# A change to a kernel

A Trainium2 kernel in Tile for eight cores. Each change is traced through the code before it is run; then its result is given, and at the end why.

## The inputs

From the reference program:

~~~python
kernel_name = 'mk_decoder_postln_d1_seqx_r4_542f23'
~~~

The reference program's inputs, by name, type and shape, before any split over the cores:

~~~text
x: bfloat16 [8, 512, 256]
ctx_1024: bfloat16 [8, 512, 256]
L0_attn_Wqkv: bfloat16 [256, 768]
L0_attn_Wout: bfloat16 [256, 256]
L0_xattn_w_q: bfloat16 [256, 256]
L0_xattn_b_q: bfloat16 [256]
L0_xattn_w_k: bfloat16 [256, 256]
L0_xattn_b_k: bfloat16 [256]
L0_xattn_w_v: bfloat16 [256, 256]
L0_xattn_b_v: bfloat16 [256]
L0_xattn_w_o: bfloat16 [256, 256]
L0_xattn_b_o: bfloat16 [256]
L0_ffn_gate_w: bfloat16 [8, 256]
L0_ffn_we_gate: bfloat16 [8, 256, 256]
L0_ffn_we_up: bfloat16 [8, 256, 256]
L0_ffn_we_down: bfloat16 [8, 256, 256]
L0_ffn_ws_gate: bfloat16 [512, 256]
L0_ffn_ws_up: bfloat16 [512, 256]
L0_ffn_ws_down: bfloat16 [256, 512]
~~~

## The kernel

This version passes the check below.

~~~python
import numpy as np
import ml_dtypes
import concourse.bass as bass
from concourse import mybir
BF = mybir.dt.bfloat16
F32 = mybir.dt.float32
U32 = mybir.dt.uint32
ALU = mybir.AluOpType
ACTF = mybir.ActivationFunctionType
AX = mybir.AxisListType
T = 512
D = 256
H = 16
HD = 16
E = 8
LIMIT = 60.0
CAP = 1280
NB = 4
EPS = 1e-5
def input_shard_spec():
    s = ("core_a", "core_b", "hbm")
    return {
        "x": (s, None, None),
        "ctx_1024": (s, None, None),
        "L0_ffn_we_gate": (s, None, None),
        "L0_ffn_we_up": (s, None, None),
        "L0_ffn_we_down": (s, None, None),
    }
def _consts():
    bf = ml_dtypes.bfloat16
    inv_freq = 1.0 / 10000.0 ** (np.arange(0, HD, 2, dtype=np.float32) / HD)
    freqs = np.arange(T, dtype=np.float32)[:, None] * inv_freq[None, :]
    emb = np.concatenate([freqs, freqs], -1)
    cos = np.tile(np.cos(emb).T, (8, 1))
    sin = np.tile(np.sin(emb).T, (8, 1))
    p = np.arange(128)
    hm = (p[:, None] // HD == np.arange(8)[None, :])
    ident = np.eye(128)
    upper = (p[:, None] < p[None, :])
    mask = np.repeat((p[:, None] % 64 // HD == np.arange(4)[None, :])[:, :, None], 128, 2).reshape(128, 512)
    cb = np.concatenate([ident, upper, np.ones((128, 128)), hm, cos, sin, mask], 1).astype(bf)
    iota = np.tile(np.arange(8, dtype=np.float32), (128, 1))
    cf = np.concatenate([np.eye(128), iota, hm], 1).astype(np.float32)
    r = np.arange(8)
    prior = np.tile((r[None, :] < r[:, None]).astype(np.float32)[:, None, :], (1, 128, 1))
    return cb, cf, prior
class K:
    def evac(self, nc):
        return nc.scalar.copy if self.tail else nc.vector.tensor_copy
def load_all(k, tc, ins):
    nc = tc.nc
    cb, cf, prior = _consts()
    k.cb_d = nc.inline_tensor(cb, name="cst_bf")
    k.cf_d = nc.inline_tensor(cf, name="cst_f32")
    k.prior_d = nc.inline_tensor(prior, name="cst_prior")
    p = k.pers
    k.x = p.tile([128, 4, D], BF, name="x")
    k.ctx = p.tile([128, 4, D], BF, name="ctx")
    k.ci = p.tile([128, 392], BF, name="ci")
    k.cs = p.tile([128, 1024], BF, name="cs")
    k.mask = p.tile([128, 4, 128], BF, name="mask")
    k.cf = p.tile([128, 144], F32, name="cf")
    k.prior = p.tile([128, 8], F32, name="prior")
    k.wk_ = p.tile([128, 2, D], BF, name="wk_")
    k.wq_ = p.tile([128, 2, D], BF, name="wq_")
    k.wv_ = p.tile([128, 2, D], BF, name="wv_")
    k.wout = p.tile([128, 2, D], BF, name="wout")
    k.xw = p.tile([128, 4, 2, D], BF, name="xw")
    k.bq = p.tile([128, 2], BF, name="bq")
    k.bvo = p.tile([128, 2, D], BF, name="bvo")
    nc.gpsimd.memset(k.bvo[:], 0.0)
    k.gw = p.tile([8, D], BF, name="gw")
    k.wn = p.tile([128, 3, 2, D], BF, name="wn")
    k.wsn = p.tile([128, 2, 4, D], BF, name="wsn")
    k.wsd = p.tile([128, 2, 2, D], BF, name="wsd")
    k.ident, k.upper, k.ones, k.hmb = k.ci[:, 0:128], k.ci[:, 128:256], k.ci[:, 256:384], k.ci[:, 384:392]
    k.cos, k.sin = k.cs[:, 0:512], k.cs[:, 512:1024]
    k.identf, k.iota8, k.hm = k.cf[:, 0:128], k.cf[:, 128:136], k.cf[:, 136:144]
    r2 = lambda a: a.rearrange("(n p) d -> p n d", p=128)
    W = ins["L0_attn_Wqkv"]
    nc.sync.dma_start(out=k.ci[:], in_=k.cb_d[:, 0:392])
    nc.sync.dma_start(out=k.x[:], in_=r2(ins["x"][0]))
    nc.sync.dma_start(out=k.wq_[:], in_=r2(W[:, 0:256]))
    nc.sync.dma_start(out=k.wk_[:], in_=r2(W[:, 256:512]))
    nc.sync.dma_start(out=k.cs[:], in_=k.cb_d[:, 392:1416])
    nc.sync.dma_start(out=k.mask[:], in_=k.cb_d[:, 1416:1928].rearrange("p (h t) -> p h t", h=4))
    nc.sync.dma_start(out=k.cf[:], in_=k.cf_d[:, :])
    nc.sync.dma_start(out=k.wv_[:], in_=r2(W[:, 512:768]))
    for i, n in enumerate(("gate", "up", "down")):
        nc.sync.dma_start(out=k.wn[:, i], in_=r2(ins["L0_ffn_we_" + n][0]))
    nc.sync.dma_start(out=k.wout[:], in_=r2(ins["L0_attn_Wout"]))
    nc.sync.dma_start(out=k.ctx[:], in_=r2(ins["ctx_1024"][0]))
    for i, n in enumerate(("q", "k", "v", "o")):
        nc.sync.dma_start(out=k.xw[:, i], in_=r2(ins["L0_xattn_w_" + n]))
    with nc.allow_non_contiguous_dma(reason="small bias column load"):
        nc.sync.dma_start(out=k.bq[:], in_=ins["L0_xattn_b_q"].rearrange("(n p) -> p n", p=128))
    nc.sync.dma_start(out=k.bvo[0:1, 0], in_=ins["L0_xattn_b_v"].rearrange("(o d) -> o d", o=1))
    nc.sync.dma_start(out=k.bvo[0:1, 1], in_=ins["L0_xattn_b_o"].rearrange("(o d) -> o d", o=1))
    nc.sync.dma_start(out=k.gw[:], in_=ins["L0_ffn_gate_w"][:, :])
    for i, n in enumerate(("gate", "up")):
        nc.sync.dma_start(out=k.wsn[:, i], in_=r2(ins["L0_ffn_ws_" + n]))
    nc.sync.dma_start(out=k.wsd[:], in_=ins["L0_ffn_ws_down"][:, :].rearrange("(n p) (c i) -> p n c i", p=128, c=2))
    pid = nc.sync.partition_id()
    nc.sync.dma_start(out=k.prior[:], in_=k.prior_d[bass.ds(pid, 1), :, :].rearrange("o p r -> p (o r)"))
def transpose_to(k, nc, dst, srcs, evac):
    ps = k.pm.tile([128, len(srcs), 128], BF, name="tp", tag="m")
    for i, s in enumerate(srcs):
        nc.tensor.transpose(ps[:, i], s, k.ident)
    evac(dst, ps[:])
def keep_warm(k, tc, n, pool, w, r):
    nc = tc.nc
    if pool is k.ps:
        o = pool.tile([128, 1024], F32, name="warm_s", tag="s")
    else:
        o = pool.tile([128, H, HD + 1], F32, name="warm_v", tag="pv")[:].rearrange("p h c -> p (h c)")
    c = r.shape[-1]
    for _ in range(n):
        nc.tensor.matmul(o[:, 0:c], lhsT=w, rhs=r, start=True, stop=True)
def input_T(k, tc, dst, src, evs):
    nc = tc.nc
    for d in range(2):
        transpose_to(k, nc, dst[:, d].rearrange("p (n t) -> p n t", t=128),
                     [src[:, n, d * 128:(d + 1) * 128] for n in range(4)], evs[d])
def rotated(k, tc, w, name, eng):
    r = k.pers.tile([128, 2, D], BF, name=name)
    sv = w[:].rearrange("p n (i two) -> p n i two", two=2)
    dv = r[:].rearrange("p n (i two) -> p n i two", two=2)
    eng.tensor_scalar(dv[:, :, :, 0], sv[:, :, :, 1], -1.0, 1.0, ALU.mult, ALU.mult)
    eng.tensor_copy(dv[:, :, :, 1], sv[:, :, :, 0])
    return r
def self_k(k, tc, t, tok):
    nc = tc.nc
    c = slice(t * 128, (t + 1) * 128)
    n = tok.stop - tok.start
    ps = k.pm.tile([128, n], F32, name="qp", tag="m")
    pr = k.pm.tile([128, n], F32, name="qr", tag="m")
    for d in range(2):
        nc.tensor.matmul(ps[:], lhsT=k.wk_[:, d, c], rhs=k.xT[:, d, tok], start=(d == 0), stop=(d == 1))
    for d in range(2):
        nc.tensor.matmul(pr[:], lhsT=k.wkr[:, d, c], rhs=k.xT[:, d, tok], start=(d == 0), stop=(d == 1))
    a = k.wk.tile([128, n], BF, name=f"ra{n}")
    b = k.wk.tile([128, n], BF, name=f"rb{n}")
    nc.vector.tensor_tensor(a[:], ps[:], k.cos[:, tok], ALU.mult)
    nc.vector.tensor_tensor(b[:], pr[:], k.sin[:, tok], ALU.mult)
    nc.vector.tensor_tensor(k.sK[:, t, tok], a[:], b[:], ALU.add)
def mask_q(k, tc, q, qm, ts=(0, 1)):
    for t in ts:
        tc.nc.vector.tensor_tensor(qm[:, t], q[:, t].unsqueeze(1).to_broadcast([128, 4, 128]), k.mask[:], ALU.mult)
def self_q_part(k, tc, b, q, qm, ts):
    nc = tc.nc
    tok = slice(b * 128, (b + 1) * 128)
    n = len(ts)
    ps = k.pm.tile([128, 2, n, 128], F32, name="sq", tag="m")
    for i, w in enumerate((k.wq_, k.wqr)):
        for j, t in enumerate(ts):
            for d in range(2):
                nc.tensor.matmul(ps[:, i, j], lhsT=w[:, d, t * 128:(t + 1) * 128], rhs=k.xT[:, d, tok], start=(d == 0), stop=(d == 1))
    a = k.wk.tile([128, n, 128], BF, name=f"qa{n}")
    c = k.wk.tile([128, n, 128], BF, name=f"qb{n}")
    nc.vector.tensor_tensor(a[:], ps[:, 0], k.cos[:, tok].unsqueeze(1).to_broadcast([128, n, 128]), ALU.mult)
    nc.vector.tensor_tensor(c[:], ps[:, 1], k.sin[:, tok].unsqueeze(1).to_broadcast([128, n, 128]), ALU.mult)
    nc.vector.tensor_tensor(q[:, ts[0]:ts[-1] + 1], a[:], c[:], ALU.add)
    mask_q(k, tc, q, qm, ts)
def self_q(k, tc, b):
    q = k.qp.tile([128, 2, 128], BF, name="q")
    qm = k.qp.tile([128, 2, 4, 128], BF, name="qm")
    self_q_part(k, tc, b, q, qm, (0, 1))
    return q, qm
def vproj_half(k, tc, va, half, srcT, w, bias, ev):
    nc = tc.nc
    ps = k.pm.tile([128, 2, D], F32, name="vps", tag="m")
    for j in range(2):
        n = half * 2 + j
        for d in range(2):
            nc.tensor.matmul(ps[:, j], lhsT=srcT[:, d, n * 128:(n + 1) * 128], rhs=w(d), start=(d == 0), stop=(d == 1 and bias is None))
        if bias is not None:
            nc.tensor.matmul(ps[:, j], lhsT=k.ones, rhs=bias, start=False, stop=True)
    ev(va[:, half * 2:half * 2 + 2, :, 0:HD], ps[:].rearrange("p j (h c) -> p j h c", c=HD))
def cross_w(k, tc, i, ev):
    transpose_to(k, tc.nc, k.xwT[:, i].rearrange("p a (b c) -> p (a b) c", c=128),
                 [k.xw[:, i, b, a * 128:(a + 1) * 128] for a in range(2) for b in range(2)], ev)
def cross_k(k, tc, t, ev):
    nc = tc.nc
    ps = k.pm.tile([128, T], F32, name="xk", tag="m")
    for d in range(2):
        nc.tensor.matmul(ps[:], lhsT=k.xwT[:, 1, d, t * 128:(t + 1) * 128], rhs=k.cT[:, d], start=(d == 0), stop=(d == 1))
    ev(k.xK[:, t], ps[:])
def cross_q(k, tc, x1T):
    nc = tc.nc
    ps = k.pm.tile([128, 2, 128], F32, name="xq", tag="m")
    for t in range(2):
        for d in range(2):
            nc.tensor.matmul(ps[:, t], lhsT=k.xwT[:, 0, d, t * 128:(t + 1) * 128], rhs=x1T[:, d], start=(d == 0), stop=(d == 1))
    q = k.qp.tile([128, 2, 128], BF, name="xq_")
    nc.vector.tensor_tensor(q[:], ps[:], k.bqf[:].unsqueeze(2).to_broadcast([128, 2, 128]), ALU.add)
    qm = k.qp.tile([128, 2, 4, 128], BF, name="xqm", bufs=3)
    mask_q(k, tc, q, qm)
    return q, qm
def gate_w(k, tc):
    nc = tc.nc
    ps = k.pm.tile([128, 2, 8], BF, name="gps", tag="m")
    for d in range(2):
        nc.tensor.transpose(ps[:, d], k.gw[:, d * 128:(d + 1) * 128], k.ident[0:8, 0:8])
    nc.vector.tensor_copy(k.gwT[:], ps[:])
def shared_w(k, tc, e, m):
    nc = tc.nc
    blk = (lambda a, b: k.wsn[:, m, e * 2 + b, a * 128:(a + 1) * 128]) if m < 2 else (
        lambda a, b: k.wsd[:, b, e, a * 128:(a + 1) * 128])
    ev = nc.vector.tensor_copy if m < 2 else (lambda o, i: nc.vector.tensor_scalar(o, i, 0.5, None, ALU.mult))
    transpose_to(k, nc, k.wsT[:, e, m].rearrange("p a (b c) -> p (a b) c", c=128),
                 [blk(a, b) for a in range(2) for b in range(2)], ev)
def weight(k, e, m, a):
    if e >= 8:
        return k.wsT[:, e - 8, m, a]
    o = (m * 2 + a) * D
    return k.wT[:, e, o:o + D]
def norms(k, tc, src, n, dst):
    nc = tc.nc
    sq = k.wk.tile([128, 2, n * 128], BF, name=f"nsq{n}")
    nc.gpsimd.tensor_tensor(sq[:], src, src, ALU.mult)
    yield 0.0, 6
    ps = k.pm.tile([128, 16, n], F32, name="nps", tag="m")
    for t in range(2):
        for j in range(n):
            nc.tensor.matmul(ps[:, t * 8:(t + 1) * 8, j], lhsT=sq[:, t, j * 128:(j + 1) * 128], rhs=k.hmb, start=True, stop=True)
    nc.vector.tensor_reduce(dst, ps[:], AX.X, ALU.max)
    yield 0.05 * n, 0
def bound(k, tc):
    nc = tc.nc
    nq = k.sm.tile([128, 2, 2, 16], F32, name="nq")
    nc.vector.tensor_reduce(nq[:, 0], k.nq[:].rearrange("p f b h -> p f h b"), AX.X, ALU.max)
    nc.vector.tensor_copy(nq[:, 1], k.nk[:])
    yield 0.0, 1
    ps = k.pm.tile([32, 2, 128], F32, name="bps", tag="m")
    for i in range(2):
        nc.tensor.transpose(ps[:, i], nq[:, i].rearrange("p f h -> p (f h)"), k.identf)
    mx = k.sm.tile([32, 2], F32, name="bmx")
    nc.vector.tensor_reduce(mx[:], ps[:], AX.X, ALU.max)
    pr = k.sm.tile([32, 1], F32, name="bpr")
    nc.vector.tensor_tensor(pr[:], mx[:, 0:1], mx[:, 1:2], ALU.mult)
    nc.vector.tensor_scalar(k.safe[:], pr[:], (4.0 * LIMIT) ** 2, None, ALU.is_le)
    yield 0.3, 0
class Phase:
    def __init__(self, k, tc, Km, VA, q):
        self.k, self.tc, self.Km, self.VA, self.q = k, tc, Km, VA, q
        self.s, self.pt, self.pv = {}, {}, {}
    def qk(self, b, u):
        k, nc = self.k, self.tc.nc
        t, kt = u // 4, u % 4
        s = k.ps.tile([128, 2, 4, 128], F32, name="s", tag="s")
        for g in range(2):
            r = slice(64 * g, 64 * g + 64)
            nc.tensor.matmul(s[:, g].rearrange("p h q -> p (h q)"), lhsT=self.Km[r, t, kt * 128:(kt + 1) * 128],
                             rhs=self.q[b][r, t].rearrange("p h q -> p (h q)"), start=True, stop=True, tile_position=(64 * g, 0))
        self.s[b, u] = s
    def exp(self, b, u):
        k, nc = self.k, self.tc.nc
        pt = k.pp.tile([128, 2, 4, 128], BF, name="pt")
        nc.scalar.activation(pt[:], self.s.pop((b, u))[:], ACTF.Exp, scale=0.25)
        self.pt[b, u] = pt
    def idle(self, b, n):
        k, nc = self.k, self.tc.nc
        for _ in range(n):
            nc.tensor.matmul(self.pv[b][:, 0:8].rearrange("p h c -> p (h c)"), lhsT=k.wz[:, 0:128], rhs=k.wz[:, 0:8 * (HD + 1)], start=False, stop=False)
    def av(self, b, u):
        k, nc = self.k, self.tc.nc
        if u == 0:
            self.pv[b] = k.pv.tile([128, H, HD + 1], F32, name="pv", tag="pv")
        pt, t, kt = self.pt.pop((b, u)), u // 4, u % 4
        for hh in range(8):
            h = t * 8 + hh
            nc.tensor.matmul(self.pv[b][:, h], lhsT=pt[:, hh // 4, hh % 4], rhs=self.VA[:, kt, h], start=(u + hh == 0), stop=(u == 7 and hh == 7))
def normalise(k, tc, pv):
    nc = tc.nc
    rc = k.sm.tile([128, H], F32, name="rc")
    nc.vector.reciprocal(rc[:], pv[:, :, HD])
    att = k.wk.tile([128, D], BF, name="att")
    nc.vector.tensor_tensor(att[:].rearrange("p (h c) -> p h c", c=HD), pv[:, :, 0:HD],
                            rc[:].unsqueeze(2).to_broadcast([128, H, HD]), ALU.mult)
    return att
def safe_attention(k, tc, qm, Km, VA):
    nc = tc.nc
    pv = k.pv.tile([128, H, HD + 1], F32, name="pv", tag="pv")
    for h in range(H):
        s = k.pm.tile([128, T], F32, name="fs", tag="m")
        g = h // 4 % 2
        r = slice(64 * g, 64 * g + 64)
        nc.tensor.matmul(s[:], lhsT=qm[r, h // 8, h % 4], rhs=Km[r, h // 8], start=True, stop=True, tile_position=(64 * g, 0))
        mx = k.sm.tile([128, 1], F32, name="fmx")
        nc.vector.tensor_reduce(mx[:], s[:], AX.X, ALU.max)
        nc.vector.tensor_scalar(mx[:], mx[:], -0.25, None, ALU.mult)
        pr = k.wk.tile([128, 4, 128], BF, name="fp")
        nc.scalar.activation(pr[:].rearrange("p n t -> p (n t)"), s[:], ACTF.Exp, bias=mx[:], scale=0.25)
        pt = k.wk.tile([128, 4, 128], BF, name="fpt")
        transpose_to(k, nc, pt[:], [pr[:, n] for n in range(4)], nc.vector.tensor_copy)
        for kt in range(4):
            nc.tensor.matmul(pv[:, h], lhsT=pt[:, kt], rhs=VA[:, kt, h], start=(kt == 0), stop=(kt == 3))
    return normalise(k, tc, pv)
def layernorm(k, tc, h, out, rs=None):
    nc = tc.nc
    st = k.sm.tile([128, 6], F32, name="st")
    mv = k.sm.tile([128, 2], F32, name="mv")
    nc.vector.bn_stats(st[:], h)
    nc.vector.bn_aggr(mv[:], st[:])
    ve = k.sm.tile([128, 1], F32, name="ve")
    nc.vector.tensor_scalar(ve[:], mv[:, 1:2], EPS, None, ALU.add)
    if rs is None:
        rs = k.sm.tile([128, 1], F32, name="rs")[:]
    nc.gpsimd.tensor_tensor(rs, ve[:], k.mhalf[:], ALU.pow)
    yield 0.0, 3
    nc.vector.tensor_scalar(out, h, mv[:, 0:1], rs, ALU.subtract, ALU.mult)
def post_attn(k, tc, att, w, resid, bias, x1):
    nc = tc.nc
    aT = k.wk.tile([128, 2, 128], BF, name="aT")
    ps = k.pm.tile([128, 2, 128], BF, name="atp", tag="m")
    for d in range(2):
        nc.tensor.transpose(ps[:, d], att[:, d * 128:(d + 1) * 128], k.ident)
    k.evac(nc)(aT[:], ps[:])
    yield 0.15, 1
    po = k.pm.tile([128, D], F32, name="po", tag="m")
    h = k.wk.tile([128, D], F32, name="hres", bufs=3)
    if bias is not None:
        nc.tensor.matmul(po[:], lhsT=k.ones, rhs=bias, start=True, stop=False)
    for d in range(2):
        nc.tensor.matmul(po[:], lhsT=aT[:, d], rhs=w(d), start=(d == 0 and bias is None), stop=(d == 1))
    nc.vector.tensor_tensor(h[:], po[:], resid, ALU.add)
    yield 0.3, 0
    yield from layernorm(k, tc, h[:], x1)
def transpose_f32(k, tc, x1, dsts):
    nc = tc.nc
    ps = k.pm.tile([128, 2, 128], F32, name="xtp", tag="m")
    for d in range(2):
        nc.tensor.transpose(ps[:, d], x1[:, d * 128:(d + 1) * 128], k.identf)
    k.evac(nc)(dsts[0], ps[:])
    for o in dsts[1:]:
        nc.gpsimd.tensor_copy(o, dsts[0])
def route(k, tc, b, x2Tf):
    nc = tc.nc
    lp = k.pm.tile([128, 8], F32, name="lp", tag="m")
    for d in range(2):
        nc.tensor.matmul(lp[:], lhsT=x2Tf[:, d], rhs=k.gwT[:, d], start=(d == 0), stop=(d == 1))
    mx = k.sm.tile([128, 8], F32, name="mx")
    ix = k.sm.tile([128, 8], U32, name="ix")
    nc.vector.max(mx[:], lp[:])
    nc.vector.max_index(ix[:], mx[:], lp[:])
    nc.vector.tensor_tensor(k.sel[:, b], k.iota8.unsqueeze(1).to_broadcast([128, 2, 8]), ix[:, 0:2].unsqueeze(2).to_broadcast([128, 2, 8]), ALU.is_equal)
    return mx
def route_w(k, tc, b, mx):
    nc = tc.nc
    ex = k.sm.tile([128, 8], F32, name="ex")
    nc.vector.tensor_scalar(ex[:], mx[:], mx[:, 0:1], None, ALU.subtract)
    nc.scalar.activation(ex[:], ex[:], ACTF.Tanh, scale=0.5)
    yield 0.1, 1
    z = k.sm.tile([128, 1], F32, name="z")
    om = k.sm.tile([128, 8], F32, name="om")
    nc.vector.tensor_scalar(om[:], ex[:], -1.0, 1.0, ALU.mult, ALU.add)
    nc.vector.reciprocal(om[:], om[:])
    nc.vector.scalar_tensor_tensor(ex[:], ex[:], 1.0, om[:], ALU.add, ALU.mult, accum_out=z[:])
    den = k.sm.tile([128, 1], F32, name="den")
    nc.vector.scalar_tensor_tensor(den[:], z[:], 1e-20, ex[:, 1:2], ALU.mult, ALU.add)
    nc.vector.tensor_tensor(den[:], den[:], ex[:, 0:1], ALU.add)
    nc.vector.reciprocal(den[:], den[:])
    w = k.sm.tile([128, 2], F32, name="w")
    nc.vector.tensor_scalar(w[:], ex[:, 0:2], den[:], 0.5, ALU.mult, ALU.mult)
    w1 = k.sm.tile([128, 8], F32, name="w1")
    nc.vector.tensor_scalar(w1[:], k.sel[:, b, 1], w[:, 1:2], None, ALU.mult)
    nc.vector.scalar_tensor_tensor(k.wts[:, b], k.sel[:, b, 0], w[:, 0:1], w1[:], ALU.mult, ALU.add)
def count_send(k, tc, cc, every, sem):
    nc = tc.nc
    cp = k.pm.tile([128, 9], F32, name="cp", tag="m")
    for m in range(4):
        for j in range(2):
            nc.tensor.matmul(cp[:, 0:8], lhsT=k.ones, rhs=k.sel[:, m, j], start=(m + j == 0), stop=(m + j == 4))
    nc.tensor.matmul(cp[:, 8:9], lhsT=k.ones[0:32, :], rhs=k.safe[:], start=True, stop=True)
    cnt = k.sm.tile([128, 9], F32, name="cnt")
    nc.vector.tensor_copy(cnt[:], cp[:])
    inc = cc.remote_dma_broadcast_einops(every[:], cnt[:], remote_sem=sem, repeat="R p f -> S p R f")
    cc.wait_inc(sem, inc, acquire=[every[:]])
def local_pos(k, tc):
    nc = tc.nc
    cl = k.pm.tile([128, 4, 8], F32, name="cl", tag="m")
    for n in range(4):
        for m in range(n + 1):
            for j in range(2):
                nc.tensor.matmul(cl[:, n], lhsT=k.upper if m == n else k.ones, rhs=k.sel[:, m, j], start=(m + j == 0), stop=(m == n and j == 1))
    loc = k.sm.tile([128, 4, 8], F32, name="loc")
    nc.vector.tensor_copy(loc[:], cl[:])
    return loc
def capacity(k, tc, every, loc, comb):
    nc = tc.nc
    m = k.sm.tile([128, 8, 8], F32, name="cm")
    nc.vector.tensor_tensor(m[:], every[:, :, 0:8], k.prior[:].unsqueeze(2).to_broadcast([128, 8, 8]), ALU.mult)
    off = k.sm.tile([128, 8], F32, name="off")
    nc.vector.tensor_reduce(off[:], m[:].rearrange("p r e -> p e r"), AX.X, ALU.add)
    pos = k.sm.tile([128, 4, 8], F32, name="pos")
    nc.vector.tensor_tensor(pos[:], loc[:], off[:].unsqueeze(1).to_broadcast([128, 4, 8]), ALU.add)
    nc.vector.scalar_tensor_tensor(comb[:], pos[:], float(CAP), k.wts[:], ALU.is_lt, ALU.mult)
PAIRS = ((8, 9), (0, 1), (2, 3), (4, 5), (6, 7))
def moe_pair(k, tc, b, n, x2T, x2, y0, eo):
    yield from moe_stages(k, tc, b, n, x2T, x2, y0, eo)
    k.pairs[b] += 1
def moe_stages(k, tc, b, n, x2T, x2, y0, eo):
    nc = tc.nc
    pr = PAIRS[n]
    act = k.ap.tile([128, 2, 2, 128], BF, name="act")
    s = k.wk.tile([128, 2, 2, 128], F32, name="sil", bufs=3)
    s2 = k.wk.tile([128, 2, 2, 128], BF, name="sil2")
    f = lambda a: a.rearrange("p j i t -> p (j i t)")
    u = None
    def up(m, ps):
        for j, e in enumerate(pr):
            for it in range(2):
                for d in range(2):
                    nc.tensor.matmul(ps[:, j, it], lhsT=weight(k, e, m, d)[:, it * 128:(it + 1) * 128], rhs=x2T[:, d], start=(d == 0), stop=(d == 1))
    if k.tail:
        gu = k.ps.tile([128, 2, 2, 2, 128], F32, name="gu", tag="s")
        g, u = gu[:, 0], gu[:, 1]
    else:
        g = k.pm.tile([128, 2, 2, 128], F32, name="g", tag="m")[:]
    up(0, g)
    yield 0.5, 1
    if u is None:
        u = k.pm.tile([128, 2, 2, 128], F32, name="u", tag="m")[:]
    up(1, u)
    if k.exps_done:
        nc.scalar.activation(f(s2[:]), f(g), ACTF.Silu)
        nc.vector.scalar_tensor_tensor(f(act[:]), f(s2[:]), 2.0, f(u), ALU.mult, ALU.mult)
    else:
        nc.scalar.activation(f(s[:]), f(g), ACTF.Tanh, scale=0.5)
        nc.vector.scalar_tensor_tensor(f(s2[:]), f(s[:]), 1.0, f(g), ALU.add, ALU.mult)
        if k.tail:
            us = k.wk.tile([128, 2, 2, 128], BF, name="us")
            nc.scalar.copy(f(us[:]), f(u))
            u = us[:]
        nc.vector.tensor_tensor(f(act[:]), f(u), f(s2[:]), ALU.mult)
    yield 0.5, 2
    if n == 0:
        y = k.pm.tile([128, D], F32, name="y", tag="m")
        for j in range(2):
            for it in range(2):
                nc.tensor.matmul(y[:], lhsT=act[:, j, it], rhs=weight(k, 8 + j, 2, it), start=(j == 0 and it == 0), stop=(j == 1 and it == 1))
        nc.vector.tensor_tensor(y0, y[:], x2, ALU.add)
        yield 0.5, 0
    else:
        y = k.pm.tile([128, 2, D], F32, name="ye", tag="m")
        for j in range(2):
            for it in range(2):
                nc.tensor.matmul(y[:, j], lhsT=act[:, j, it], rhs=weight(k, pr[j], 2, it), start=(it == 0), stop=(it == 1))
        if k.comb is not None:
            yield 0.5, 1
            for j in range(2):
                c = k.comb[:, b, pr[j]:pr[j] + 1]
                if j in VIA_ACT:
                    k.weighted[b].append(pr[j])
                    nc.scalar.activation(eo[:, pr[j]], y[:, j], ACTF.Copy, scale=c)
                else:
                    nc.vector.scalar_tensor_tensor(y0, y[:, j], c, y0, ALU.mult, ALU.add)
            yield 0.0, 0
        else:
            k.waiting[b] += list(pr)
            yield 0.5, 1
            nc.scalar.copy(eo[:, pr[0]:pr[0] + 2], y[:])
            yield 0.0, 0
def combine(k, tc, b, comb, eo, y0, out, rs=None):
    nc = tc.nc
    h = y0
    if es := k.waiting[b] + k.weighted[b]:
        dg = k.wk.tile([128, 8, 128], BF, name="dg")
        for i, e in enumerate(k.waiting[b]):
            if i % 8 < 5:
                nc.vector.tensor_scalar(dg[:, e], k.ident, comb[:, b, e:e + 1], None, ALU.mult)
            else:
                nc.scalar.activation(dg[:, e], k.ident, ACTF.Copy, scale=comb[:, b, e:e + 1])
        yield 0.0, 0
        y = k.pm.tile([128, D], F32, name="yc", tag="m")
        for e in es:
            nc.tensor.matmul(y[:], lhsT=k.ident if e in k.weighted[b] else dg[:, e], rhs=eo[:, e], start=(e == es[0]), stop=(e == es[-1]))
        ht = k.wk.tile([128, D], F32, name="hres", bufs=3)
        nc.vector.tensor_tensor(ht[:], y[:], y0, ALU.add)
        h = ht[:]
    yield from layernorm(k, tc, h, out, rs)
def output(k, tc, cc, out, b, mine, dst, sems):
    nc = tc.nc
    n = 128 // len(sems)
    parts = [slice(i * n, (i + 1) * n) for i in range(len(sems))]
    incs = [cc.remote_dma_broadcast_einops(dst[p], mine[p], remote_sem=sem, repeat="R p f -> S p R f") for p, sem in zip(parts, sems)]
    for p, sem, inc in zip(parts, sems, incs):
        cc.wait_inc(sem, inc, acquire=[dst[p]])
        nc.sync.dma_start(out=out[:, b * 128 + p.start:b * 128 + p.stop].rearrange("r p d -> p r d"), in_=dst[p])
BA, BX = 0.5, 0.5
def run(gen):
    for _ in gen:
        pass
SW = 4
IDLE = 0.3
VIA_ACT = (0, 1)
class Fillers:
    def __init__(self, k, tc):
        self.k, self.tc = k, tc
        self.step, self.urgent, self.queue, self.credit = 0, [], [], 0.0
    def add(self, gen, urgent=False, delay=0):
        (self.urgent if urgent else self.queue).append([self.step + delay, gen])
    def tick(self, budget, live=2):
        self.credit = have = min(self.credit + budget, 1.2)
        for item in list(self.urgent):
            while item[0] <= self.step:
                r = next(item[1], None)
                if r is None:
                    self.urgent.remove(item)
                    break
                self.credit -= r[0]
                item[0] = self.step + r[1]
        progress = True
        while self.credit > 0 and progress and self.queue:
            progress = False
            for item in self.queue[:live]:
                if item[0] <= self.step:
                    r = next(item[1], None)
                    progress = True
                    if r is None:
                        self.queue.remove(item)
                    else:
                        self.credit -= r[0]
                        item[0] = self.step + r[1]
                    break
        self.step += 1
        return have - self.credit
    def sweep(self, live):
        for item in self.queue[:live]:
            if item[0] <= self.step:
                r = next(item[1], None)
                if r is None:
                    self.queue.remove(item)
                else:
                    item[0] = self.step + r[1]
        self.step += 1
    @property
    def busy(self):
        return bool(self.urgent or self.queue)
def simple(pe, *fs):
    def gen():
        for f in fs:
            f()
            yield pe, 0
    return gen()
def kernel(tc, ins, outs):
    nc = tc.nc
    out = outs[0]
    k = K()
    k.exps_done = k.tail = False
    k.pairs = [0] * NB
    k.comb = None
    k.waiting = [[] for _ in range(NB)]
    k.weighted = [[] for _ in range(NB)]
    ET = mybir.EngineType
    from contextlib import ExitStack
    with ExitStack() as es:
        k.pers = es.enter_context(tc.sbuf_pool(name="pers", bufs=1))
        k.wk = es.enter_context(tc.sbuf_pool(name="wk", bufs=2))
        k.qp = es.enter_context(tc.sbuf_pool(name="qp", bufs=2))
        k.ap = es.enter_context(tc.sbuf_pool(name="ap", bufs=3))
        k.sm = es.enter_context(tc.sbuf_pool(name="sm", bufs=2))
        k.pp = es.enter_context(tc.sbuf_pool(name="pp", bufs=5))
        k.ps = es.enter_context(tc.psum_pool(name="ps", bufs=2))
        k.pm = es.enter_context(tc.psum_pool(name="pm", bufs=3))
        k.pv = es.enter_context(tc.psum_pool(name="pvp", bufs=1))
        p = k.pers
        cast = nc.vector.tensor_copy
        k.mhalf = p.tile([128, 1], F32, name="mhalf")
        k.sel = p.tile([128, 4, 2, 8], BF, name="sel")
        k.wts = p.tile([128, 4, 8], F32, name="wts")
        k.nq = p.tile([128, 2, 4, 16], F32, name="nq")
        k.nk = p.tile([128, 2, 16], F32, name="nk")
        k.safe = p.tile([32, 1], BF, name="safe")
        k.xT = p.tile([128, 2, T], BF, name="xT")
        k.cT = p.tile([128, 2, T], BF, name="cT")
        k.sK = p.tile([128, 2, T], BF, name="sK")
        k.xK = p.tile([128, 2, T], BF, name="xK")
        k.sV = p.tile([128, 4, H, HD + 1], BF, name="sV")
        k.xV = p.tile([128, 4, H, HD + 1], BF, name="xV")
        k.xwT = p.tile([128, 4, 2, D], BF, name="xwT")
        k.bqf = p.tile([128, 2], F32, name="bqf")
        k.gwT = p.tile([128, 2, 8], F32, name="gwT")
        k.wsT = p.tile([128, 2, 3, 2, D], BF, name="wsT")
        k.wTm = p.tile([128, 3, 2, D], BF, name="wTm")
        k.wT = p.tile([128, 8, 3 * 2 * D], BF, name="wT")
        x1 = p.tile([128, 4, D], F32, name="x1")
        x2 = p.tile([128, 4, D], F32, name="x2")
        y0 = x2
        x2T = p.tile([128, 4, 2, 128], BF, name="x2T")
        eo = p.tile([128, 4, 8, D], BF, name="eo")
        every = p.tile([128, 8, 9], F32, name="everycnt")
        comb = p.tile([128, 4, 8], F32, name="comb")
        mine = p.tile([128, 4, D], BF, name="mine")
        dst = [p.tile([128, 8, D], BF, name=f"every{b}") for b in range(NB)]
        unsafe = p.tile([128, 1], mybir.dt.int32, name="unsafe")
        def expert_w():
            for m in range(3):
                transpose_to(k, nc, k.wTm[:, m].rearrange("p a (b c) -> p (a b) c", c=128),
                             [k.wn[:, m, b, a * 128:(a + 1) * 128] for a in range(2) for b in range(2)], cast)
                if m < 2:
                    yield 0.3, 0
            with tc.collective(replica_groups=[list(range(8))], shared_outs=[k.wT[:]], sems=1) as cc:
                (recv,) = cc.sems
                inc = cc.remote_dma_broadcast_einops(k.wT[:], k.wTm[:].rearrange("p m a d -> p (m a d)"), remote_sem=recv, repeat="R p f -> S p R f")
                cc.wait_inc(recv, inc, acquire=[k.wT[:]])
            yield 0.3, 0
        F = Fillers(k, tc)
        load_all(k, tc, ins)
        nc.gpsimd.memset(k.mhalf[:], -0.5)
        warm = p.tile([128, 1], F32, name="warm")
        nc.scalar.activation(warm[:], k.mhalf[:], ACTF.Exp)
        nc.gpsimd.memset(k.sV[:, :, :, HD:HD + 1], 1.0)
        nc.gpsimd.memset(k.xV[:, :, :, HD:HD + 1], 1.0)
        es2 = es.enter_context(ExitStack())
        sq, xq = {}, {}
        sqm, xqm = {}, {}
        A = Phase(k, tc, k.sK, k.sV, sqm)
        with tc.manual_schedule(engines={ET.PE, ET.DVE, ET.Activation}):
            k.wz = p.tile([128, 512], BF, name="wz")
            nc.vector.memset(k.wz[:], 0.0)
            keep_warm(k, tc, 6, k.ps, k.wz[:, 0:128], k.wz[:])
            k.wqr = rotated(k, tc, k.wq_, "wqr", nc.vector)
            k.wkr = rotated(k, tc, k.wk_, "wkr", nc.gpsimd)
            input_T(k, tc, k.xT, k.x, (nc.scalar.copy, cast))
            sq[0] = k.qp.tile([128, 2, 128], BF, name="q")
            sqm[0] = k.qp.tile([128, 2, 4, 128], BF, name="qm")
            self_q_part(k, tc, 0, sq[0], sqm[0], (0,))
            self_k(k, tc, 0, slice(0, 256))
            keep_warm(k, tc, 5, k.ps, k.wz[:, 0:128], k.wz[:])
            A.qk(0, 0)
            A.qk(0, 1)
            self_k(k, tc, 0, slice(256, 512))
        for h in range(2):
            vproj_half(k, tc, k.sV, h, k.xT, lambda d: k.wv_[:, d], None, cast)
        self_q_part(k, tc, 0, sq[0], sqm[0], (1,))
        self_k(k, tc, 1, slice(0, 512))
        X = Phase(k, tc, k.xK, k.xV, xqm)
        xwv = lambda d: k.xwT[:, 2, d]
        def q_next(b):
            sq[b], sqm[b] = self_q(k, tc, b)
            yield 0.6, 0
            yield from norms(k, tc, sq[b][:], 1, k.nq[:, 0, b])
        def end_self(b, att):
            yield from post_attn(k, tc, att, lambda d: k.wout[:, d], k.x[:, b], None, x1[:, b])
            yield 0, 1
            x1T = k.wk.tile([128, 2, 128], BF, name="x1T")
            transpose_f32(k, tc, x1[:, b], [x1T[:]])
            yield 0.3, 1
            xq[b], xqm[b] = cross_q(k, tc, x1T)
            yield 0.3, 0
            yield from norms(k, tc, xq[b][:], 1, k.nq[:, 1, b])
        def end_cross(b, att):
            yield from post_attn(k, tc, att, lambda d: k.xwT[:, 3, d], x1[:, b], k.bvo[:, 1], x2[:, b])
            yield 0, 1
            x2Tf = k.wk.tile([128, 2, 128], F32, name="x2Tf")
            transpose_f32(k, tc, x2[:, b], [x2Tf[:], x2T[:, b]])
            for n in range(5):
                F.add(moe_pair(k, tc, b, n, x2T[:, b], x2[:, b], y0[:, b], eo[:, b]), delay=1)
            yield 0.3, 1
            mo = route(k, tc, b, x2Tf)
            if b < NB - 1:
                yield 0.1, 0
                yield from route_w(k, tc, b, mo)
            else:
                k.last_w = route_w(k, tc, b, mo)
        F.add(norms(k, tc, sq[0][:], 1, k.nq[:, 0, 0]), delay=3)
        F.add(expert_w(), delay=2)
        F.add(norms(k, tc, k.sK[:], 4, k.nk[:, 0]), delay=4)
        F.add(simple(0.3, lambda: input_T(k, tc, k.cT, k.ctx, (cast, cast))))
        F.add(simple(0.3, lambda: cross_w(k, tc, 0, cast), lambda: cast(k.bqf[:], k.bq[:]), lambda: cross_w(k, tc, 1, cast)))
        F.add(simple(0.5, lambda: cross_k(k, tc, 0, cast), lambda: cross_k(k, tc, 1, cast)))
        F.add(simple(0.3, lambda: cross_w(k, tc, 2, cast), lambda: cross_w(k, tc, 3, cast)))
        F.add(norms(k, tc, k.xK[:], 4, k.nk[:, 1]))
        F.add(simple(0.6, *[lambda h=h: vproj_half(k, tc, k.xV, h, k.cT, xwv, k.bvo[:, 0], cast) for h in range(2)]))
        F.add(simple(0.1, lambda: gate_w(k, tc)))
        F.add(simple(0.3, *[lambda e=e, m=m: shared_w(k, tc, e, m) for e in range(2) for m in range(3)]))
        units = [(ph, b, u) for ph, b in ((A, 0), (A, 1), (A, 2), (X, 0), (A, 3), (X, 1), (X, 2), (X, 3)) for u in range(8)]
        for i, (ph, b, u) in enumerate(units):
            ph.exp(b, u)
            if i + 2 < len(units):
                units[i + 2][0].qk(*units[i + 2][1:])
            if u % 2:
                ph.av(b, u - 1)
                ph.av(b, u)
            if ph is A and u == 1 and b + 1 < NB:
                F.add(q_next(b + 1), urgent=True)
            if u == 7:
                att = normalise(k, tc, ph.pv.pop(b))
                F.add((end_self if ph is A else end_cross)(b, att), urgent=True, delay=1)
            used = F.tick(BA if ph is A else BX)
            if 0 < u < 7:
                ph.idle(b, int(max(0.0, IDLE - used) / 0.07))
            if i == 50:
                F.add(bound(k, tc))
            if i == 44:
                oc = es2.enter_context(tc.collective(replica_groups=[list(range(8))], shared_outs=[every[:]] + [d[:] for d in dst], sems=6))
        k.tail = k.exps_done = True
        chains = [item[1] for item in F.urgent]
        F.urgent.clear()
        while chains:
            with tc.high_priority():
                chains = [c for c in chains if next(c, None) is not None]
            F.tick(0.6, live=3)
        with tc.high_priority():
            count_send(k, tc, oc, every, oc.sems[0])
            loc = local_pos(k, tc)
            run(k.last_w)
        for _ in range(4):
            F.tick(0.6, live=3)
        with tc.high_priority():
            capacity(k, tc, every, loc, comb)
        k.comb = comb
        def finish(b):
            rs = mine[:, b - 1, 0:2].bitcast(F32) if b == NB - 1 else None
            yield from combine(k, tc, b, comb, eo[:, b], y0[:, b], mine[:, b], rs)
            output(k, tc, oc, out, b, mine[:, b], dst[b], oc.sems[1 + b:2 + b] if b < NB - 1 else oc.sems[NB:])
        b, last = 0, None
        while b < NB or last:
            if b < NB and k.pairs[b] == 5 and last is None:
                last = finish(b)
                b += 1
            if last:
                with tc.high_priority():
                    if next(last, None) is None:
                        last = None
            F.sweep(SW)
        es2.close()
        fl = k.sm.tile([128, 1], F32, name="fl")
        nc.vector.tensor_reduce(fl[:], every[:, :, 8], AX.X, ALU.add)
        nc.vector.tensor_scalar(unsafe[:], fl[:], 8 * 32 - 0.5, None, ALU.is_lt)
        flag = nc.values_load(unsafe[0:1, 0:1], min_val=0, max_val=1)
        with tc.If(flag > 0):
            k.tail = k.exps_done = False
            k.waiting = [[] for _ in range(NB)]
            k.weighted = [[] for _ in range(NB)]
            for b in range(NB):
                q, qm = self_q(k, tc, b)
                att = safe_attention(k, tc, qm, k.sK, k.sV)
                run(post_attn(k, tc, att, lambda d: k.wout[:, d], k.x[:, b], None, x1[:, b]))
            for b in range(NB):
                x1T = k.wk.tile([128, 2, 128], BF, name="x1T")
                transpose_f32(k, tc, x1[:, b], [x1T[:]])
                q, qm = cross_q(k, tc, x1T)
                att = safe_attention(k, tc, qm, k.xK, k.xV)
                run(post_attn(k, tc, att, lambda d: k.xwT[:, 3, d], x1[:, b], k.bvo[:, 1], x2[:, b]))
                x2Tf = k.wk.tile([128, 2, 128], F32, name="x2Tf")
                transpose_f32(k, tc, x2[:, b], [x2Tf[:], x2T[:, b]])
                run(route_w(k, tc, b, route(k, tc, b, x2Tf)))
            with tc.collective(replica_groups=[list(range(8))], shared_outs=[every[:]] + [d[:] for d in dst], sems=5) as oc:
                count_send(k, tc, oc, every, oc.sems[0])
                loc = local_pos(k, tc)
                capacity(k, tc, every, loc, comb)
                for b in range(NB):
                    for n in range(5):
                        run(moe_pair(k, tc, b, n, x2T[:, b], x2[:, b], y0[:, b], eo[:, b]))
                    run(combine(k, tc, b, comb, eo[:, b], y0[:, b], mine[:, b]))
                    output(k, tc, oc, out, b, mine[:, b], dst[b], oc.sems[1 + b:2 + b])
~~~

## The check

Each version is built for the chip and then run in the instruction-level simulator with its race detector on. The run must end, and the outputs must be finite and agree with the reference within bounds. A version can fail by a data race, a semaphore race, a deadlock, NaN or inf, wrong values, a read of memory that it has not written, or a refusal by the build. The simulator fills memory that was never written with NaN and refuses most reads of bytes that still belong to an earlier tile. Tile gives a tile its slot at its first write; tiles of one tag take their slots in the order in which the code first writes them, while other ready work may be reordered; a deadlock over slots is found when the kernel is built.

## Change 1, to the kernel above

~~~diff
--- before.py
+++ after.py
@@ -491,6 +491,9 @@
 def run(gen):
     for _ in gen:
         pass
+def both(a, b):
+    for _ in zip(a, b):
+        yield
 SW = 4
 IDLE = 0.3
 VIA_ACT = (0, 1)
@@ -650,6 +653,7 @@
             xq[b], xqm[b] = cross_q(k, tc, x1T)
             yield 0.3, 0
             yield from norms(k, tc, xq[b][:], 1, k.nq[:, 1, b])
+        late_w = []
         def end_cross(b, att):
             yield from post_attn(k, tc, att, lambda d: k.xwT[:, 3, d], x1[:, b], k.bvo[:, 1], x2[:, b])
             yield 0, 1
@@ -659,11 +663,11 @@
                 F.add(moe_pair(k, tc, b, n, x2T[:, b], x2[:, b], y0[:, b], eo[:, b]), delay=1)
             yield 0.3, 1
             mo = route(k, tc, b, x2Tf)
-            if b < NB - 1:
+            if b < NB - 2:
                 yield 0.1, 0
                 yield from route_w(k, tc, b, mo)
             else:
-                k.last_w = route_w(k, tc, b, mo)
+                late_w.append(route_w(k, tc, b, mo))
         F.add(norms(k, tc, sq[0][:], 1, k.nq[:, 0, 0]), delay=3)
         F.add(expert_w(), delay=2)
         F.add(norms(k, tc, k.sK[:], 4, k.nk[:, 0]), delay=4)
@@ -705,7 +709,7 @@
         with tc.high_priority():
             count_send(k, tc, oc, every, oc.sems[0])
             loc = local_pos(k, tc)
-            run(k.last_w)
+            run(both(*late_w))
         for _ in range(4):
             F.tick(0.6, live=3)
         with tc.high_priority():
~~~

### Trace

1. The hunks in order.
   - `both(a, b)` is new: it iterates `zip(a, b)` and yields once per pair.
   - `late_w = []` is a new Python list captured by `end_cross`.
   - The condition becomes `b < NB - 2`, so blocks 0 and 1 run `route_w` inline, while blocks 2 and 3 append their generators. Touched: `k.wts[:, 2]`, `k.wts[:, 3]`, and the `sm` tags `mx`, `ex`, `z`, `om`, `den`, `w`, `w1` (2 slots each).
   - `run(k.last_w)` becomes `run(both(*late_w))`, between `local_pos` and `capacity`.

2. Does `both(*late_w)` receive exactly two arguments? With NB = 4, b = 0 and b = 1 satisfy `b < 2`; b = 2 and b = 3 do not. The unit list ends with (X, 2), (X, 3), and each adds one `end_cross` to `F.urgent`. Whatever remains there is moved into `chains` and driven until `next(c, None)` is None. Both appends therefore precede `run(...)`, with block 2 first. The call is well formed.

3. Do the held `mx` tiles overflow their tag? `route` writes `mx` for block 2, then for block 3. `sm` has bufs=2, and both stay live until `late_w` runs. No third `mx` is first written between them; the next belongs to the `tc.If` branch. `ex` also gets two live tiles in two slots. Two live tiles in two slots make no cycle.

4. How far does `zip` drive each generator? `route_w` has one `yield 0.1, 1`, placed after the Tanh activation; everything after it runs on the second `next`.
   - Trip 1: `zip` calls next on block 2, tracing subtract and Tanh up to the yield. It then calls next on block 3, tracing the same up to the yield. `both` yields.
   - Trip 2: `zip` calls next on block 2. The remainder is traced: `om`, the reciprocal, `z`, `den`, `w`, `w1`, and the final `scalar_tensor_tensor(k.wts[:, b], ...)` with b = 2. Block 2 then raises StopIteration.
   - `zip` stops at the first exhausted iterator and does not advance the second. `both` ends, and so does `run`.

   Block 3 stays suspended at its only yield, so its second half is never traced.

5. Is there another writer of `k.wts[:, 3]` before its first read? The tile is created by `k.wts = p.tile([128, 4, 8], F32, name="wts")` in `pers`, with no memset on it. Its only writer is the last line of `route_w`. Block 0 writes floats 0..7 of each partition, block 1 writes 8..15, block 2 writes 16..23. Floats 24..31, bytes 96..127 of the row, have no writer. The `run(route_w(k, tc, b, route(...)))` under `tc.If(flag > 0)` comes later and is conditional, so it does not cover the main path.

6. Who reads those bytes? `capacity` executes `scalar_tensor_tensor(comb[:], pos[:], float(CAP), k.wts[:], ALU.is_lt, ALU.mult)`. `k.wts[:]` covers all 4 x 8 floats per partition, including the unwritten 8. The read is on the only main path and is not conditional. The unwritten bytes carry the simulator's NaN fill, and a comparison result of 0 or 1 multiplied by NaN remains NaN. `comb[:, 3]` would then scale the `eo` values in `moe_stages` for block 3 and reach `mine[:, 3]` through `combine`. Every core runs the same code, so all eight do this.

7. Could the suspended generator cause something earlier? Block 3's `ex` has been written by DVE and rewritten by Activation in place, and nothing waits on it. No semaphore increment or collective wait sits in the missing half. `count_send` uses `k.sel` and `k.safe`; `route` writes `k.sel[:, b]` before returning `mx`, so `sel` for block 3 exists. The counts and `every` are complete, and the remote wait is unaffected.

8. Do the other operands stay legal? Block 2's late half uses the same SBUF tiles, dtypes and engines as before; only its place in the order changes. It reads `k.sel[:, 2]`, written once. Until `k.comb = comb` after `capacity`, `moe_stages` does not use the weights, so delaying block 2 moves no read ahead of its write. Space does not change.

9. Weighing. One fault is found and it holds on every schedule: `zip` drops the second half of block 3's routing, and `capacity` reads `k.wts[:, 3]` with no writer. NaN downstream is the consequence of that read, so the unwritten read ranks first. No race or slot cycle precedes it. The forecast is a failure by a read of never-written memory, with NaN as its closest alternative description.

Verdict before the run: it reads memory that it has not written, or goes out of bounds (chance of passing: 3 in 100).

### Result

The version read memory that it had not written, or went out of bounds.

~~~text
concourse.bass_interp.WorkerFailure: Worker process crashed during simulation: 1 (exit code 1), 2 (exit code 1), 3 (exit code 1), 4 (exit code 1), 7 (exit code 1), 8 (exit code 1)
Worker 1 raised RuntimeError: Attempt to read data for sbuf tensor wts_123 (id: 8) accessed memory that's partially uninitialized
(The other workers' errors are in this exception's `raised`, and on stderr.)
~~~

## Trying a fix

Steps 4 to 6 found this fault: the message's `wts_123` is `k.wts`, and the partially uninitialized part is block 3's floats 24 to 31 of each partition, left unwritten by the `zip` in `both`. The repair must advance both generators until each is exhausted; mending `both` itself keeps the interleaving.

~~~diff
--- before.py
+++ after.py
@@ -493,5 +493,7 @@
         pass
 def both(a, b):
-    for _ in zip(a, b):
+    live = [a, b]
+    while live:
+        live = [g for g in live if next(g, None) is not None]
         yield
 SW = 4
~~~

Each `route_w` yields a tuple once, so the first round traces both Tanh halves and the second traces both remainders, block 2 first. All of `k.wts` is then written before `capacity`. The new risk is slots: two live `mx` and two live `ex` tiles fit the two slots of `sm`, while `z` to `w1` are used block by block. A second fault that the first one hid remains possible, though no line points to one. Chance of passing: 93 in 100.

The patched version passed the check.

The run confirms that both `route_w` generators now run to their end and that no second fault stops the check; the patched version was not run on a chip. The patch cures the fault: the missing instructions are traced again. It writes no explicit wait and gives up nothing, as blocks 2 and 3 still alternate half by half. The printed code shows no other place with this slip.

## Why change 1 failed

Python's `zip` ends at its first exhausted iterator, so code after a last yield is traced only if something resumes that generator once more. The first kernel was protected by `run(k.last_w)`, which drained a single generator; block 2's `route_w` was drained inside `end_cross`.

A chip would be harmed too (not run): the instructions are absent from the program, so block 3's expert weights would come from whatever bytes SBUF held.

The trace in hindsight. The forecast before the first run was right, and by the real cause. Step 4 decided it, by running `zip` for two rounds; steps 5 and 6 added the missing writer and the reader `capacity`. Their numbers hold on a recount. Step 8 is incomplete: it speaks of block 2's late half, while the change delays the whole of block 2's `route_w`, its subtract and Tanh included. That does no harm, since `capacity` is the only reader of `k.wts` and still comes later; the patched version keeps this delay and passes. Step 6's path of NaN through `comb` to `mine[:, 3]` is not what ended the run: six workers stopped with errors, and worker 1's, the only one shown, is the unwritten read, which comes before that path.

To carry over. When a change interleaves generators that emit instructions, count the resumptions each one gets: code after the last yield is traced only if that generator is resumed to its end, and `zip` over two generators leaves one unfinished when the other ends.
